# A change to a kernel

A Trainium2 kernel in raw Bass. Each change is traced through the code before it is run; then its result is given, and at the end why.

## The inputs

From the reference program:

~~~python
kernel_name = 'mk_dlrm_tower_d1_rec_r8_a99a77'
~~~

The reference program's inputs, by name, type and shape:

~~~text
dense_ctx: float32 [2048, 16]
ids: int32 [2048, 32]
tbl_0: float32 [125000, 64]
tbl_1: float32 [1000, 64]
tbl_2: float32 [1000, 64]
tbl_3: float32 [1000, 64]
tbl_4: float32 [12500, 64]
tbl_5: float32 [1250, 64]
tbl_6: float32 [12500, 64]
tbl_7: float32 [1250, 64]
tbl_8: float32 [1250, 64]
tbl_9: float32 [1000, 64]
tbl_10: float32 [1000, 64]
tbl_11: float32 [125000, 64]
tbl_12: float32 [12500, 64]
tbl_13: float32 [125000, 64]
tbl_14: float32 [12500, 64]
tbl_15: float32 [1000, 64]
tbl_16: float32 [1000, 64]
tbl_17: float32 [12500, 64]
tbl_18: float32 [12500, 64]
tbl_19: float32 [12500, 64]
tbl_20: float32 [1250, 64]
tbl_21: float32 [12500, 64]
tbl_22: float32 [1000, 64]
tbl_23: float32 [1000, 64]
tbl_24: float32 [1250, 64]
tbl_25: float32 [1000, 64]
tbl_26: float32 [1000, 64]
tbl_27: float32 [1000, 64]
tbl_28: float32 [1250, 64]
tbl_29: float32 [1250, 64]
tbl_30: float32 [1250, 64]
tbl_31: float32 [1000, 64]
W_top1: float32 [512, 512]
b_top1: float32 [512]
W_top2: float32 [512, 256]
b_top2: float32 [256]
W_top3: float32 [256, 1]
L0_rec_w: float32 [496, 64, 64]
~~~

## The kernel

This version passes the check below.

~~~python
from contextlib import ExitStack
import concourse.bass as bass
from concourse import mybir
BATCH, FIELDS, EMBED, CTX = 2048, 32, 64, 16
HID1, HID2 = 512, 256
P = 128
TILE = 512
TILES = BATCH // TILE
SUBS = TILE // P
DUOS = FIELDS // 2
PAIRS = FIELDS * (FIELDS - 1) // 2
def pair_index(i, j):
    return i * (FIELDS - 1) - i * (i - 1) // 2 + j - i - 1
ROUND = 4
BSTEPS = range(19, 3, -1)
BDUOS = slice(DUOS - ROUND, DUOS)
def order_chunks():
    chunks, ops, turned = [], [], []
    todo = []
    for i in range(FIELDS - 2, -1, -1):
        todo.append([i, (i + 1) // 2 + (i % 2 == 0), DUOS - 1 - (ROUND if i in BSTEPS else 0), i % 2 == 0])
    while todo:
        step = todo[0]
        if len(todo) == 2 and todo[1][2] > step[2]:
            step = todo[1]
        i, low, top, half = step
        c = len(chunks)
        due = BSTEPS[len(turned)] if len(turned) < len(BSTEPS) else -1
        if c % ROUND == 0 and i <= due:
            turned.append(c // ROUND)
            chunks += [(due, q, False) for q in range(DUOS - ROUND, DUOS)]
            ops += [(c, 2), (c + 2, 2)]
            continue
        if half and (c % 4 == 3 or top < low):
            chunks.append((i, i // 2, True))
            ops.append((c, 1))
            step[3] = False
        elif top == low or c % 4 == 3:
            chunks.append((i, top, False))
            ops.append((c, 1))
            step[2] -= 1
        else:
            chunks += [(i, top - 1, False), (i, top, False)]
            ops.append((c, 2))
            step[2] -= 2
        if step[2] < low and not step[3]:
            todo.remove(step)
    return chunks, ops, turned
CHUNKS, OPS, TURNED = order_chunks()
NTURN = len(TURNED)
NCHUNK = len(CHUNKS)
ROUNDS = NCHUNK // ROUND
KTILES = NCHUNK * 2 // P
ROUNDS_KT = ROUNDS // KTILES
assert NTURN == ROUNDS_KT
STRAIGHT = [r for r in range(ROUNDS) if r not in TURNED]
PLACE = {r: divmod(n, ROUNDS_KT) for n, r in enumerate(STRAIGHT)}
PLACE.update({r: (KTILES - 1, n) for n, r in enumerate(TURNED)})
LAST_OF_KT = [max(r for r in range(ROUNDS) if PLACE[r][0] == kt) for kt in range(KTILES)]
ZOUT = [0, 1, 3, 2]
STRAIGHT_THROUGH = [sum(x <= r for x in STRAIGHT) for r in range(ROUNDS)]
HALVES = [c for c, (_, _, half) in enumerate(CHUNKS) if half]
LAST_OF_STEP = {i: max(c for c, ch in enumerate(CHUNKS) if ch[0] == i) for i in range(FIELDS - 1)}
FIRST_OF_STEP = {i: min(c for c, ch in enumerate(CHUNKS) if ch[0] == i) for i in range(FIELDS - 1)}
LAST_OF_Q = [max(c for c, ch in enumerate(CHUNKS) if ch[1] == q) for q in range(DUOS)]
OPS_THROUGH = {}
for _n, (_c, _k) in enumerate(OPS):
    for _d in range(_k):
        OPS_THROUGH[_c + _d] = _n + 1
NOPS = len(OPS)
assert all(LAST_OF_STEP[_i] > LAST_OF_STEP[_i + 1] for _i in range(1, FIELDS - 2))
SLOT_PAIRS = 31
def order_groups():
    groups, cur = [], []
    for i in range(FIELDS - 2, -1, -1):
        if cur and sum(FIELDS - 1 - k for k in cur) + FIELDS - 1 - i > SLOT_PAIRS:
            groups.append(cur)
            cur = []
        cur.append(i)
    return groups + [cur]
GROUPS = order_groups()
NGROUP = len(GROUPS)
GROUP_OF = {i: g for g, steps in enumerate(GROUPS) for i in steps}
G_FIRST = [pair_index(steps[-1], steps[-1] + 1) for steps in GROUPS]
G_PAIRS = [sum(FIELDS - 1 - i for i in steps) for steps in GROUPS]
WSLOTS = 4
STAGES = 3
HALF_PAIRS = (SLOT_PAIRS + 1) // 2
WLEAD, DLEAD = 8, 4
assert NGROUP % WSLOTS == 0
MSLOTS = 4
LEVELS = 6
SUMS_FROM_DUO = 4
MLP_STEPS = HID1 // P + HID2 // P + 1
GATHERS = 16 * 2 * SUBS
def z_row(c, upper):
    r, g = divmod(c, ROUND)
    kt, s = PLACE[r]
    return kt * P + 32 * g + 2 * s + upper
def w1_rows():
    rows = [0] * (KTILES * P)
    for c, (i, q, half) in enumerate(CHUNKS):
        rows[z_row(c, 0)] = PAIRS + HALVES.index(c) if half else pair_index(i, 2 * q)
        rows[z_row(c, 1)] = pair_index(i, 2 * q + 1)
    return rows
FIRST_OF_DUO = {m: FIRST_OF_STEP[min(2 * m + 1, FIELDS - 2)] for m in range(DUOS)}
MLP_AFTER_ROUND = {0: 1, 1: 1, 2: 1, 3: 1, 4: 1, 5: 1, 6: 1}
TURN_ROUND = max(LAST_OF_KT[1] + 1, TURNED[-1] + SUBS + 2)
AHEAD = 3
def order_events(first, last):
    ev, duos, weights, blocks = [], [], [], []
    if first:
        ev += [(kind, g) for g in range(STAGES) for kind in ("whigh", "wlow")]
        for n in range(AHEAD):
            ev += [("duo", DUOS - 1 - n), ("split", DUOS - 1 - n)]
    else:
        blocks = [("mlp", n) for n in range(MLP_STEPS)]
    for m in range(DUOS - 1 - AHEAD, -1, -1):
        free = LAST_OF_STEP[2 * (m + MSLOTS)] // ROUND if m + MSLOTS < DUOS else -1
        soon = FIRST_OF_DUO[m] // ROUND - (DLEAD if first else 5)
        duos.append((max(free, soon), m))
    if not last:
        for m in range(DUOS - 1, DUOS - 1 - AHEAD, -1):
            duos.append((LAST_OF_Q[m] // ROUND, m - DUOS))
    if first:
        for g in range(STAGES, NGROUP):
            past = g - STAGES - 1 - WSLOTS
            free = LAST_OF_STEP[GROUPS[past][-1]] // ROUND if past >= 0 else -1
            weights.append((max(free, FIRST_OF_STEP[GROUPS[g][0]] // ROUND - WLEAD), g))
    split, low, busy = [], [], -2
    for r in range(-1, ROUNDS):
        if r >= 0:
            ev.append(("round", r))
            if r or not first:
                ev.append(("reduce", r - 1))
            if r == 0 and not first:
                ev.append(("zout", -1))
            for kt in (0, 1):
                if r - 1 == LAST_OF_KT[kt]:
                    ev.append(("zout", kt))
            if first and r - 1 == max(LAST_OF_KT[1], TURNED[-1]):
                ev.append(("zout", KTILES - 1))
            if not first and r == TURN_ROUND:
                ev += [("turn", 0), ("zout", KTILES - 1)]
            ev += split + low
            split, low = [], []
            if not first:
                for n in range(1, NTURN, 2):
                    if 0 <= r - TURNED[n] - 1 < SUBS:
                        ev.append(("sum", (n, r - TURNED[n] - 1)))
            for _ in range(MLP_AFTER_ROUND.get(r, 0) if blocks else 0):
                ev.append(blocks.pop(0))
        if duos and duos[0][0] <= r and r - busy >= (2 if duos[0][1] < 0 else 1) and not (first and split):
            busy = r
            m = duos.pop(0)[1]
            ev.append(("duo", m))
            split = [("split", m)]
        if weights and weights[0][0] <= r:
            g = weights.pop(0)[1]
            ev.append(("whigh", g))
            low = [("wlow", g)]
    return ev + split + low + [("duo", m) if k == 0 else ("split", m) for _, m in duos for k in (0, 1)]
def dlrm_tower(nc, const, ids, wsrc, w1, w2, w3, b1, b2, ctx_t, tables, out):
    F32, F32R, I32 = mybir.dt.float32, mybir.dt.float32r, mybir.dt.int32
    ALU, ACT = mybir.AluOpType, mybir.ActivationFunctionType
    SLOT, HALF = SLOT_PAIRS * EMBED, HALF_PAIRS * EMBED
    LOW, UP = slice(0, EMBED), slice(EMBED, P)
    with ExitStack() as stack:
        def sb(name, shape, dt=F32):
            return stack.enter_context(nc.sbuf_tensor(name, shape, dt))
        def sem(name):
            return stack.enter_context(nc.semaphore(name))
        const_sb = sb("const_sb", [P, const.shape[1]])
        ident = const_sb[:, 0:P]
        sel = const_sb[:, P:P + 62]
        half_sel = const_sb[:, P + 62:].rearrange("p (h n) -> p h n", n=32)
        idx = sb("idx", [P, FIELDS * SUBS], I32)
        emb = sb("emb", [P, DUOS, SUBS, P])
        e_t = sb("e_t", [P, DUOS, TILE])
        halves = sb("halves", [P, MSLOTS, 2, 2, TILE], F32R)
        w_sb = sb("w_sb", [P, WSLOTS, EMBED + SLOT], F32R)
        shared = sb("shared", [P, 2 * STAGES * HALF])
        raw_w, high_w = (shared[:, k * STAGES * HALF:(k + 1) * STAGES * HALF].rearrange("p (s n) -> p s n", s=STAGES)
                         for k in (0, 1))
        h1 = shared[:, 0:HID1 // P * TILE].rearrange("p (m n) -> p m n", n=TILE)
        turned_prod = shared[:, HID1 // P * TILE:][:, 0:2 * SUBS * TILE].rearrange("p (b s n) -> p b s n", b=2, s=SUBS)
        turned_z = sb("turned_z", [P, SUBS, P])
        h2 = sb("h2", [P, HID2 // P, TILE])
        prod = sb("prod", [P, 2 * ROUND, TILE])
        half_prod = sb("half_prod", [P, 2, TILE])
        z_sb = sb("z_sb", [P, KTILES, TILE])
        w1_sb = sb("w1_sb", [P, KTILES, HID1])
        w2_sb = sb("w2_sb", [P, HID1 // P, HID2])
        w3_sb = sb("w3_sb", [P, HID2 // P])
        b1_sb = sb("b1_sb", [P, HID1 // P])
        b2_sb = sb("b2_sb", [P, HID2 // P])
        y_sb = sb("y_sb", [1, TILE])
        w_split = nc.dram_tensor("w_split", [P, PAIRS * EMBED], F32)
        main_ps = stack.enter_context(nc.psum_tensor("main_ps", [P, ROUND, TILE], F32))
        z_ps = stack.enter_context(nc.psum_tensor("z_ps", [P, 2, TILE], F32))
        t_ps = stack.enter_context(nc.psum_tensor("t_ps", [P, TILE], F32))
        y_ps = stack.enter_context(nc.psum_tensor("y_ps", [P, TILE], F32))
        const_in = sem("const_in")
        mlp_in = sem("mlp_in")
        ctx_in = sem("ctx_in")
        idx_in = sem("idx_in")
        gathered = [sem(f"gathered{m}") for m in range(DUOS)]
        raw_in = [sem(f"raw_in{s}") for s in range(STAGES)]
        stored = [sem(f"stored{s}") for s in range(STAGES)]
        w_in = [sem(f"w_in{s}") for s in range(WSLOTS)]
        w_hi = sem("w_hi")
        w_lo = sem("w_lo")
        cleared = sem("cleared")
        transposed = sem("transposed")
        e_hi = sem("e_hi")
        e_kept = sem("e_kept")
        e_lo = sem("e_lo")
        moving = sem("moving")
        mains = sem("mains")
        products = sem("products")
        reduced = sem("reduced")
        pool_sums = sem("pool_sums")
        act_sums = sem("act_sums")
        turned = sem("turned")
        z_out = sem("z_out")
        mlp_ps = sem("mlp_ps")
        mlp_act = sem("mlp_act")
        y_out = sem("y_out")
        block = stack.enter_context(nc.Block())
        def duo_done(t, m):
            return DUOS * t + DUOS - m
        def w_columns(c):
            i, q, half = CHUNKS[c]
            g = GROUP_OF[i]
            p = pair_index(i, 2 * q + 1) - 1 - G_FIRST[g]
            return w_sb[:, g % WSLOTS, (p + 1) * EMBED:(p + 3) * EMBED]
        def w_turned(i):
            g = GROUP_OF[i]
            p = pair_index(i, 2 * (DUOS - ROUND)) - G_FIRST[g]
            return w_sb[:, g % WSLOTS, (p + 1) * EMBED:(p + 1 + 2 * ROUND) * EMBED]
        def rounds_reduced(t, r, first=False):
            if first:
                return r + 1
            return len(STRAIGHT) * t + NTURN + (STRAIGHT_THROUGH[r] if r >= 0 else
                                                STRAIGHT_THROUGH[r + ROUNDS] - len(STRAIGHT))
        def z_bank(kt, first):
            if kt == KTILES - 1:
                return y_ps[:, :] if first else z_ps[:, 0, :]
            return (z_ps[:, 0, :], z_ps[:, 1, :], y_ps[:, :])[kt]
        def turned_columns(n):
            return turned_z[:, :, :].rearrange("p s (g n u) -> p s g n u", g=ROUND, u=2)[:, :, :, n, :]
        def loop_bank(n):
            return (y_ps, z_ps[:, 1, :])[n % 2]
        def final_bank(n):
            return main_ps[:, n, :] if n < ROUND else (y_ps, t_ps, z_ps[:, 0, :])[n - ROUND]
        def group_halves(g):
            n = (G_PAIRS[g] + 1) // 2
            return n, ((LOW, G_FIRST[g], 0), (UP, G_FIRST[g] + G_PAIRS[g] - n, 2 * n - G_PAIRS[g]))
        @block.gpsimd
        def _(pool):
            def sum_turned(t, n):
                x = turned_prod[:, 0].rearrange("p s (v k) -> p s v k", k=EMBED)
                pool.wait_ge(products, NOPS * t + OPS_THROUGH[ROUND * TURNED[n] + ROUND - 1])
                for level in range(LEVELS):
                    w = EMBED >> (level + 1)
                    if level:
                        pool.wait_ge(pool_sums, LEVELS * (NTURN // 2 * (t - 1) + n // 2) + level)
                    if w > 1:
                        out, a, b = x[:, :, :, 0:w], x[:, :, :, 0:w], x[:, :, :, w:2 * w]
                    else:
                        out = turned_columns(n)
                        a, b = (x[:, :, :, k].rearrange("p s (g u) -> p s g u", u=2) for k in (0, 1))
                    nc.gpsimd.tensor_tensor(out, a, b, ALU.add).then_inc(pool_sums, 1)
            def tile(t, first):
                pool.dma_start(idx[:, :], ids[bass.ds(t, 1)].rearrange("a p n -> (a p) n")).then_inc(idx_in, 16)
                pool.wait_ge(idx_in, 16 * t + 16)
                pool.nop(nofuse=True)
                if not first:
                    pool.wait_ge(products, NOPS * (t - 1) + OPS_THROUGH[ROUND * TURNED[-1] + ROUND - 1])
                    pool.nop(nofuse=True)
                sums = list(range(0, NTURN, 2))
                for m in range(DUOS - 1, -1, -1):
                    if not first:
                        pool.wait_ge(transposed, duo_done(t - 1, m))
                        pool.nop(nofuse=True)
                    for odd in (1, 0):
                        f = 2 * m + odd
                        for s in range(SUBS):
                            pool.indirect_dma_start(
                                out=emb[:, m, s, odd * EMBED:(odd + 1) * EMBED], out_offset=None, in_=tables[f],
                                in_offset=bass.IndirectOffsetOnAxis(ap=idx[:, f * SUBS + s:f * SUBS + s + 1], axis=0),
                            ).then_inc(gathered[m], 16)
                    if not first and m <= SUMS_FROM_DUO:
                        sum_turned(t, sums.pop(0))
                if not first:
                    for n in sums:
                        sum_turned(t, n)
                for m in range(DUOS):
                    pool.wait_ge(gathered[m], GATHERS * (t + 1))
            tile(0, True)
            with pool.Fori(1, TILES) as t:
                tile(t, False)
        @block.sync
        def _(sp):
            def load_raw(g):
                if g >= STAGES:
                    sp.wait_ge(stored[g % STAGES], 4 * 16 * (g // STAGES))
                n, parts = group_halves(g)
                for rows, first, _ in parts:
                    sp.dma_start(raw_w[rows, g % STAGES, 0:n * EMBED], wsrc[:, first * EMBED:(first + n) * EMBED])\
                      .then_inc(raw_in[g % STAGES], 16)
            def store_split(g):
                n, parts = group_halves(g)
                for made, dst_rows, src in ((w_hi, LOW, high_w), (w_lo, UP, raw_w)):
                    sp.wait_ge(made, g + 1)
                    for rows, first, skip in parts:
                        sp.dma_start(w_split[dst_rows, (first + skip) * EMBED:(first + n) * EMBED],
                                     src[rows, g % STAGES, skip * EMBED:n * EMBED])\
                          .then_inc(stored[g % STAGES], 16)
            def load_ctx(t, first):
                if not first:
                    sp.wait_ge(reduced, rounds_reduced(t, HALVES[-1] // ROUND - ROUNDS))
                for n in range(2):
                    sp.dma_start(half_prod[0:CTX, n, :], ctx_t[:, bass.ds(t * TILE, TILE)]).then_inc(ctx_in, 16)
            sp.sem_inc(y_out, 16)
            load_raw(0)
            sp.dma_start(const_sb[:, :], const).then_inc(const_in, 16)
            for g in range(1, STAGES):
                load_raw(g)
            sp.wait_ge(cleared, 1)
            load_ctx(0, True)
            def load_split(t, g, first=False):
                if g >= WSLOTS or not first:
                    prev_t, prev_g = (t, g - WSLOTS) if g >= WSLOTS else (t - 1, g - WSLOTS + NGROUP)
                    sp.wait_ge(mains, NCHUNK * prev_t + LAST_OF_STEP[GROUPS[prev_g][-1]] + 1)
                cols = slice(G_FIRST[g] * EMBED, (G_FIRST[g] + G_PAIRS[g]) * EMBED)
                sp.dma_start(w_sb[:, g % WSLOTS, EMBED:EMBED + G_PAIRS[g] * EMBED].bitcast(F32), w_split[:, cols])\
                  .then_inc(w_in[g % WSLOTS], 16)
            for g in range(NGROUP):
                store_split(g)
                if g + STAGES < NGROUP:
                    load_raw(g + STAGES)
                sp.wait_ge(stored[g % STAGES], 4 * 16 * (g // STAGES + 1))
                load_split(0, g, first=True)
                if g == 8:
                    for dst, src in ((w1_sb, w1), (w2_sb, w2)):
                        sp.dma_start(dst[:, :, :], src).then_inc(mlp_in, 16)
                    for dst, src in ((w3_sb, w3), (b1_sb, b1), (b2_sb, b2)):
                        sp.dma_start(dst[:, :], src).then_inc(mlp_in, 16)
            def store_y(t):
                sp.wait_ge(mlp_act, MLP_STEPS * (t + 1) + 1)
                sp.dma_start(out[:, bass.ds(t * TILE, TILE)], y_sb[:, :]).then_inc(y_out, 16)
            with sp.Fori(1, TILES) as t:
                for g in range(NGROUP):
                    load_split(t, g)
                    if g == WSLOTS - 2:
                        load_ctx(t, False)
                    if g == WSLOTS + 1:
                        store_y(t - 1)
            store_y(TILES - 1)
            sp.wait_ge(y_out, 16 * (TILES + 1))
        @block.tensor
        def _(pe):
            def transpose_duo(t, m):
                pe.wait_ge(gathered[m], GATHERS * (t + 1))
                for s in range(SUBS):
                    last = nc.tensor.transpose(t_ps[:, s * P:(s + 1) * P], emb[:, m, s, :], ident)
                last.then_inc(transposed, 1)
            def main_products(t, r, first):
                for c in range(ROUND * r, ROUND * r + ROUND):
                    i, q, half = CHUNKS[c]
                    if c == FIRST_OF_STEP[i]:
                        pe.wait_ge(moving, FIELDS * t + FIELDS - i)
                        g = GROUP_OF[i]
                        if i == GROUPS[g][0]:
                            pe.wait_ge(w_in[g % WSLOTS], 16 * (t * (NGROUP // WSLOTS) + g // WSLOTS + 1))
                    if c >= ROUND:
                        pe.wait_ge(products, NOPS * t + OPS_THROUGH[c - ROUND])
                    elif not first:
                        pe.wait_ge(products, NOPS * (t - 1) + OPS_THROUGH[c - ROUND + NCHUNK])
                    m, odd = divmod(i, 2)
                    if r in TURNED and not first:
                        b, cols = c % ROUND, w_turned(i)
                        for part in range(2):
                            ins = nc.tensor.matmul(main_ps[:, b, :], halves[:, m % MSLOTS, odd, part, b * P:(b + 1) * P],
                                                   cols, start=(part == 0), stop=(part == 1))
                        ins.then_inc(mains, 1)
                        continue
                    nc.tensor.matmul(main_ps[:, c % ROUND, :], w_columns(c), halves[:, m % MSLOTS, odd, 0, :],
                                     start=True, stop=False)
                    nc.tensor.matmul(main_ps[:, c % ROUND, :], w_columns(c), halves[:, m % MSLOTS, odd, 1, :],
                                     start=False, stop=True).then_inc(mains, 1)
            def reduce_round(t, r, first=False):
                if r in TURNED and not first:
                    return
                kt, s = PLACE[r]
                if s == 0 and kt == 0 and not first:
                    pe.wait_ge(z_out, KTILES * t - 1)
                if s == 0 and kt == 1 and not first:
                    pe.wait_ge(mlp_act, MLP_STEPS * t + 1)
                if s == 0 and kt == 2:
                    pe.wait_ge(z_out, KTILES * t + (3 if first else 1))
                bank = z_bank(kt, first)
                pe.wait_ge(products, NOPS * t + OPS_THROUGH[ROUND * r + ROUND - 1])
                for g in range(ROUND):
                    c = ROUND * r + g
                    if CHUNKS[c][2]:
                        h = HALVES.index(c)
                        if h < 2:
                            pe.wait_ge(ctx_in, 32 * (t + 1))
                        which, what = half_sel[:, h, :], half_prod[:, h % 2, :]
                    else:
                        which, what = sel[:, 30 - 2 * s:62 - 2 * s], prod[:, c % (2 * ROUND), :]
                    last = nc.tensor.matmul(bank[32 * g:32 * g + 32, :], which, what,
                                            start=(s == 0), stop=(s == ROUNDS_KT - 1))
                last.then_inc(reduced, 1)
            def turn_sums(t):
                pe.wait_ge(z_out, KTILES * t + 1)
                pe.wait_ge(act_sums, NTURN // 2 * t)
                pe.wait_ge(pool_sums, LEVELS * NTURN // 2 * t)
                for s in range(SUBS):
                    last = nc.tensor.transpose(z_bank(KTILES - 1, False)[:, s * P:(s + 1) * P], turned_z[:, s, :], ident)
                last.then_inc(turned, 1)
            def mlp(t, n, bank, in_loop):
                if n == 0:
                    pe.wait_ge(z_out, KTILES * (t + 1))
                layer = 0 if n < HID1 // P else HID1 // P if n < MLP_STEPS - 1 else n
                pe.wait_ge(mlp_act, MLP_STEPS * t + 1 + max(layer, n - 1 if in_loop else 0))
                if n < HID1 // P:
                    w, x, m = w1_sb, z_sb, n
                elif n < MLP_STEPS - 1:
                    w, x, m = w2_sb, h1, n - HID1 // P
                else:
                    for k in range(HID2 // P):
                        last = nc.tensor.matmul(bank[0:1, :], w3_sb[:, k:k + 1], h2[:, k, :],
                                                start=(k == 0), stop=(k == HID2 // P - 1))
                    last.then_inc(mlp_ps, 1)
                    return
                for k in range(KTILES):
                    last = nc.tensor.matmul(bank[:, :], w[:, k, m * P:(m + 1) * P], x[:, k, :],
                                            start=(k == 0), stop=(k == KTILES - 1))
                last.then_inc(mlp_ps, 1)
            def tile(t, first=False, last=False):
                for kind, n in order_events(first, last):
                    if kind == "duo":
                        at, m = (t, n) if n >= 0 else (t + 1, n + DUOS)
                        if not (first and n == DUOS - 1):
                            pe.wait_ge(e_lo, duo_done(at, m) - 1)
                        transpose_duo(at, m)
                    elif kind == "round":
                        main_products(t, n, first)
                    elif kind == "reduce":
                        reduce_round(t, n, first) if n >= 0 else reduce_round(t - 1, ROUNDS - 1)
                    elif kind == "turn":
                        turn_sums(t)
                    elif kind == "mlp":
                        mlp(t - 1, n, loop_bank(n), True)
            pe.wait_ge(const_in, 16)
            pe.wait_ge(cleared, 2)
            tile(0, first=True)
            pe.wait_ge(mlp_in, 5 * 16)
            with pe.Fori(1, TILES - 1) as t:
                tile(t)
            tile(TILES - 1, last=True)
            reduce_round(TILES - 1, ROUNDS - 1)
            for n in range(MLP_STEPS):
                mlp(TILES - 1, n, final_bank(n), False)
        @block.vector
        def _(dve):
            nc.vector.memset(half_prod[LOW, :, :], 0.0).then_inc(cleared, 1)
            nc.vector.memset(w_sb[:, :, 0:EMBED].bitcast(F32), 0.0).then_inc(cleared, 1)
            def low_weights(g):
                dve.wait_ge(w_hi, g + 1)
                raw = raw_w[:, g % STAGES, 0:group_halves(g)[0] * EMBED]
                high = high_w[:, g % STAGES, 0:group_halves(g)[0] * EMBED]
                nc.vector.tensor_tensor(raw, raw, high, ALU.subtract).then_inc(w_lo, 1)
            def low_duo(t, m):
                dve.wait_ge(e_hi, duo_done(t, m))
                dve.wait_ge(e_kept, duo_done(t, m))
                nc.vector.tensor_tensor(halves[:, m % MSLOTS, 0, 1, :], t_ps[:, :],
                                        halves[:, m % MSLOTS, 0, 0, :].bitcast(F32), ALU.subtract).then_inc(e_lo, 1)
            def multiply(t, r, first):
                for c, k in OPS:
                    if c // ROUND != r:
                        continue
                    i, q, half = CHUNKS[c]
                    dve.wait_ge(mains, NCHUNK * t + c + k)
                    if half:
                        before = HALVES.index(c) - 2
                        if before >= 0:
                            dve.wait_ge(reduced, rounds_reduced(t, HALVES[before] // ROUND, first))
                        elif not first:
                            dve.wait_ge(reduced, rounds_reduced(t, HALVES[before] // ROUND - ROUNDS))
                        nc.vector.tensor_tensor(half_prod[UP, HALVES.index(c) % 2, :], main_ps[UP, c % ROUND, :],
                                                e_t[UP, q, :], ALU.mult).then_inc(products, 1)
                        continue
                    if r in TURNED and not first:
                        n = TURNED.index(r)
                        if n >= 2:
                            done = NTURN // 2 * (t - 1) + n // 2
                            dve.wait_ge(*((act_sums, done) if n % 2 else (pool_sums, LEVELS * done)))
                        a = c % ROUND
                        pairs = turned_prod[:, n % 2, a:a + k, :].rearrange("p s (q n) -> p s q n", n=P)
                        sums = main_ps[:, a:a + k, :].rearrange("p s (q n) -> p s q n", n=P)
                        rows = emb[:, BDUOS, a:a + k, :].rearrange("p q s n -> p s q n")
                        nc.vector.tensor_tensor(pairs, sums, rows, ALU.mult).then_inc(products, 1)
                        continue
                    if r >= 2 or not first:
                        dve.wait_ge(reduced, rounds_reduced(t, r - 2, first))
                    a, s = c % ROUND, c % (2 * ROUND)
                    nc.vector.tensor_tensor(prod[:, s:s + k, :], main_ps[:, a:a + k, :], e_t[:, q:q + k, :],
                                            ALU.mult).then_inc(products, 1)
            def tile(t, first=False, last=False):
                for kind, n in order_events(first, last):
                    if kind == "wlow":
                        low_weights(n)
                    elif kind == "split":
                        low_duo(*((t, n) if n >= 0 else (t + 1, n + DUOS)))
                    elif kind == "round":
                        multiply(t, n, first)
            tile(0, first=True)
            with dve.Fori(1, TILES - 1) as t:
                tile(t)
            tile(TILES - 1, last=True)
        @block.scalar
        def _(act):
            def copy(dst, src):
                return nc.scalar.activation(dst, src, ACT.Copy)
            def high_weights(g):
                act.wait_ge(raw_in[g % STAGES], 2 * 16 * (g // STAGES + 1))
                n = group_halves(g)[0] * EMBED
                copy(high_w[:, g % STAGES, 0:n].bitcast(F32R), raw_w[:, g % STAGES, 0:n]).then_inc(w_hi, 1)
            def high_duo(t, m, first):
                act.wait_ge(transposed, duo_done(t, m))
                if m + MSLOTS < DUOS:
                    act.wait_ge(mains, NCHUNK * t + LAST_OF_STEP[2 * (m + MSLOTS)] + 1)
                elif not first:
                    act.wait_ge(mains, NCHUNK * (t - 1) + LAST_OF_STEP[2 * (m + MSLOTS - DUOS)] + 1)
                copy(halves[:, m % MSLOTS, 0, 0, :], t_ps[:, :]).then_inc(e_hi, 1)
                if not first:
                    act.wait_ge(products, NOPS * (t - 1) + OPS_THROUGH[LAST_OF_Q[m]])
                copy(e_t[:, m, :], t_ps[:, :]).then_inc(e_kept, 1)
            def spread_duo(t, m):
                act.wait_ge(e_lo, duo_done(t, m))
                even, odd = halves[:, m % MSLOTS, 0], halves[:, m % MSLOTS, 1]
                for rows in (LOW, UP):
                    last = copy(odd[rows], even[UP].bitcast(F32))
                last.then_inc(moving, 1)
                act.wait_ge(moving, FIELDS * t + FIELDS - 1 - 2 * m)
                copy(even[UP], even[LOW].bitcast(F32)).then_inc(moving, 1)
            def z_tile(t, kt, first=False):
                if kt == KTILES - 1 and not first:
                    act.wait_ge(turned, t)
                else:
                    act.wait_ge(reduced, rounds_reduced(t, LAST_OF_KT[kt], first))
                if kt == 0 and not first:
                    act.wait_ge(mlp_ps, MLP_STEPS * (t - 1) + HID1 // P)
                copy(z_sb[:, kt, :], z_bank(kt, first)).then_inc(z_out, 1)
            def sum_turned(t, n, s):
                if s == 0:
                    act.wait_ge(products, NOPS * t + OPS_THROUGH[ROUND * TURNED[n] + ROUND - 1])
                for v in range(2 * ROUND):
                    x = turned_prod[:, 1, s, v * EMBED:(v + 1) * EMBED]
                    col = 32 * (v // 2) + 2 * n + v % 2
                    last = nc.scalar.activation(x, x, ACT.Copy, accum_out=turned_z[:, s, col:col + 1])
                if s == SUBS - 1:
                    last.then_inc(act_sums, 1)
            def mlp(t, n, bank):
                act.wait_ge(mlp_ps, MLP_STEPS * t + n + 1)
                if n < HID1 // P:
                    ins = nc.scalar.activation(h1[:, n, :], bank[:, :], ACT.Relu, bias=b1_sb[:, n:n + 1])
                elif n < MLP_STEPS - 1:
                    m = n - HID1 // P
                    ins = nc.scalar.activation(h2[:, m, :], bank[:, :], ACT.Relu, bias=b2_sb[:, m:m + 1])
                else:
                    act.wait_ge(y_out, 16 * (t + 1))
                    ins = copy(y_sb[:, :], bank[0:1, :])
                ins.then_inc(mlp_act, 1)
            def tile(t, first=False, last=False):
                for kind, n in order_events(first, last):
                    if kind == "whigh":
                        high_weights(n)
                    elif kind == "duo" and n >= 0:
                        high_duo(t, n, first)
                    elif kind == "duo":
                        high_duo(t + 1, n + DUOS, False)
                    elif kind == "split":
                        spread_duo(*((t, n) if n >= 0 else (t + 1, n + DUOS)))
                    elif kind == "zout":
                        z_tile(t, n, first) if n >= 0 else z_tile(t - 1, ZOUT[-1])
                    elif kind == "sum":
                        sum_turned(t, *n)
                    elif kind == "mlp":
                        mlp(t - 1, n, loop_bank(n))
            act.sem_inc(mlp_act, 1)
            tile(0, first=True)
            act.wait_ge(mlp_in, 5 * 16)
            with act.Fori(1, TILES - 1) as t:
                tile(t)
            tile(TILES - 1, last=True)
            z_tile(TILES - 1, ZOUT[-1])
            for n in range(MLP_STEPS):
                mlp(TILES - 1, n, final_bank(n))
def kernel(**inputs):
    import numpy as np
    import concourse.bacc as bacc
    from concourse.bass_utils import run_bass_kernel_spmd
    nc = bacc.Bacc("TRN2", target_bir_lowering=False, num_devices=1)
    const = np.zeros((P, P + 62 + 32 * CTX), np.float32)
    const[:, :P] = np.eye(P, dtype=np.float32)
    const[:EMBED, P + 30] = 1
    const[EMBED:, P + 31] = 1
    for h, c in enumerate(HALVES):
        s = PLACE[c // ROUND][1]
        const[h, P + 62 + 32 * h + 2 * s] = 1
        const[EMBED:, P + 62 + 32 * h + 2 * s + 1] = 1
    a = {k: np.asarray(v) for k, v in inputs.items()}
    arrays = {
        "const": const,
        "ids": a["ids"].reshape(TILES, SUBS, P, FIELDS).transpose(0, 2, 3, 1).reshape(TILES, P, FIELDS * SUBS),
        "w": a["L0_rec_w"].transpose(1, 0, 2).reshape(EMBED, PAIRS * EMBED),
        "w1": a["W_top1"][w1_rows()].reshape(KTILES, P, HID1).transpose(1, 0, 2),
        "w2": a["W_top2"].reshape(HID1 // P, P, HID2).transpose(1, 0, 2),
        "w3": a["W_top3"].reshape(HID2 // P, P).T,
        "b1": a["b_top1"].reshape(HID1 // P, P).T,
        "b2": a["b_top2"].reshape(HID2 // P, P).T,
        "ctx": a["dense_ctx"].T,
    }
    for f in range(FIELDS):
        arrays[f"tbl_{f}"] = a[f"tbl_{f}"]
    arrays = {f"in_{k}": np.ascontiguousarray(v) for k, v in arrays.items()}
    ap = {k: nc.dram_tensor(k, v.shape, mybir.dt.from_np(v.dtype), kind="ExternalInput").ap()
          for k, v in arrays.items()}
    out = nc.dram_tensor("out_y", (1, BATCH), mybir.dt.float32, kind="ExternalOutput").ap()
    dlrm_tower(nc, ap["in_const"], ap["in_ids"], ap["in_w"], ap["in_w1"], ap["in_w2"], ap["in_w3"], ap["in_b1"],
               ap["in_b2"], ap["in_ctx"], [ap[f"in_tbl_{f}"] for f in range(FIELDS)], out)
    r = run_bass_kernel_spmd(nc, [arrays], core_ids=[0])
    return r.results[0]["out_y"].reshape(BATCH, 1)
~~~

## The check

Each version is built for the chip and then run in the instruction-level simulator with its race detector on. The run must end, and the outputs must be finite and agree with the reference within bounds. A version can fail by a data race, a semaphore race, a deadlock, NaN or inf, wrong values, a read of memory that it has not written, or a refusal by the build. The simulator fills memory that was never written with NaN and refuses most reads of bytes that still belong to an earlier tile.

## Change 1, to the kernel above

~~~diff
--- before.py
+++ after.py
@@ -12,39 +12,38 @@
 def pair_index(i, j):
     return i * (FIELDS - 1) - i * (i - 1) // 2 + j - i - 1
 ROUND = 4
-BSTEPS = range(19, 3, -1)
-BDUOS = slice(DUOS - ROUND, DUOS)
+TURN = [(i, 12) for i in (20, 18, 16, 15, 13, 12, 10, 9, 8, 7, 6)] + [(i, 8) for i in (5, 4, 3, 2, 1)]
 def order_chunks():
     chunks, ops, turned = [], [], []
-    todo = []
+    todo = {}
     for i in range(FIELDS - 2, -1, -1):
-        todo.append([i, (i + 1) // 2 + (i % 2 == 0), DUOS - 1 - (ROUND if i in BSTEPS else 0), i % 2 == 0])
+        blocks = [q for step, q in TURN if step == i]
+        todo[i] = [q for q in range(DUOS - 1, i // 2 + (i % 2) - 1, -1)
+                   if not any(b <= q < b + ROUND for b in blocks)]
     while todo:
-        step = todo[0]
-        if len(todo) == 2 and todo[1][2] > step[2]:
-            step = todo[1]
-        i, low, top, half = step
-        c = len(chunks)
-        due = BSTEPS[len(turned)] if len(turned) < len(BSTEPS) else -1
-        if c % ROUND == 0 and i <= due:
+        i = next(iter(todo))
+        if len(todo) == 2 and todo[0][0] > todo[1][0]:
+            i = 0
+        c, left = len(chunks), todo[i]
+        if c % ROUND == 0 and len(turned) < len(TURN) and i <= TURN[len(turned)][0]:
+            step, block = TURN[len(turned)]
             turned.append(c // ROUND)
-            chunks += [(due, q, False) for q in range(DUOS - ROUND, DUOS)]
+            chunks += [(step, q, False) for q in range(block, block + ROUND)]
             ops += [(c, 2), (c + 2, 2)]
             continue
-        if half and (c % 4 == 3 or top < low):
-            chunks.append((i, i // 2, True))
+        half = i % 2 == 0 and left[-1] == i // 2
+        if half and (c % 4 == 3 or len(left) == 1):
+            chunks.append((i, left.pop(), True))
             ops.append((c, 1))
-            step[3] = False
-        elif top == low or c % 4 == 3:
-            chunks.append((i, top, False))
+        elif len(left) == 1 + half or c % 4 == 3 or left[1] != left[0] - 1:
+            chunks.append((i, left.pop(0), False))
             ops.append((c, 1))
-            step[2] -= 1
         else:
-            chunks += [(i, top - 1, False), (i, top, False)]
+            chunks += [(i, left[1], False), (i, left[0], False)]
             ops.append((c, 2))
-            step[2] -= 2
-        if step[2] < low and not step[3]:
-            todo.remove(step)
+            del left[:2]
+        if not left:
+            del todo[i]
     return chunks, ops, turned
 CHUNKS, OPS, TURNED = order_chunks()
 NTURN = len(TURNED)
@@ -90,7 +89,7 @@
 assert NGROUP % WSLOTS == 0
 MSLOTS = 4
 LEVELS = 6
-SUMS_FROM_DUO = 4
+SUMS_AFTER_DUO = (5, 2)
 MLP_STEPS = HID1 // P + HID2 // P + 1
 GATHERS = 16 * 2 * SUBS
 def z_row(c, upper):
@@ -234,19 +233,17 @@
             g = GROUP_OF[i]
             p = pair_index(i, 2 * q + 1) - 1 - G_FIRST[g]
             return w_sb[:, g % WSLOTS, (p + 1) * EMBED:(p + 3) * EMBED]
-        def w_turned(i):
+        def w_turned(i, q):
             g = GROUP_OF[i]
-            p = pair_index(i, 2 * (DUOS - ROUND)) - G_FIRST[g]
+            p = pair_index(i, 2 * q) - G_FIRST[g]
             return w_sb[:, g % WSLOTS, (p + 1) * EMBED:(p + 1 + 2 * ROUND) * EMBED]
         def rounds_reduced(t, r, first=False):
             if first:
                 return r + 1
             return len(STRAIGHT) * t + NTURN + (STRAIGHT_THROUGH[r] if r >= 0 else
                                                 STRAIGHT_THROUGH[r + ROUNDS] - len(STRAIGHT))
-        def z_bank(kt, first):
-            if kt == KTILES - 1:
-                return y_ps[:, :] if first else z_ps[:, 0, :]
-            return (z_ps[:, 0, :], z_ps[:, 1, :], y_ps[:, :])[kt]
+        def z_bank(kt):
+            return (z_ps[:, 0, :], z_ps[:, 1, :], z_ps[:, 0, :], y_ps[:, :])[kt]
         def turned_columns(n):
             return turned_z[:, :, :].rearrange("p s (g n u) -> p s g n u", g=ROUND, u=2)[:, :, :, n, :]
         def loop_bank(n):
@@ -275,11 +272,11 @@
                 pool.dma_start(idx[:, :], ids[bass.ds(t, 1)].rearrange("a p n -> (a p) n")).then_inc(idx_in, 16)
                 pool.wait_ge(idx_in, 16 * t + 16)
                 pool.nop(nofuse=True)
-                if not first:
-                    pool.wait_ge(products, NOPS * (t - 1) + OPS_THROUGH[ROUND * TURNED[-1] + ROUND - 1])
-                    pool.nop(nofuse=True)
                 sums = list(range(0, NTURN, 2))
                 for m in range(DUOS - 1, -1, -1):
+                    readers = [r for r, (_, q) in zip(TURNED, TURN) if q == m - ROUND + 1]
+                    if readers and not first:
+                        pool.wait_ge(products, NOPS * (t - 1) + OPS_THROUGH[ROUND * readers[-1] + ROUND - 1])
                     if not first:
                         pool.wait_ge(transposed, duo_done(t - 1, m))
                         pool.nop(nofuse=True)
@@ -290,7 +287,7 @@
                                 out=emb[:, m, s, odd * EMBED:(odd + 1) * EMBED], out_offset=None, in_=tables[f],
                                 in_offset=bass.IndirectOffsetOnAxis(ap=idx[:, f * SUBS + s:f * SUBS + s + 1], axis=0),
                             ).then_inc(gathered[m], 16)
-                    if not first and m <= SUMS_FROM_DUO:
+                    if not first and m in SUMS_AFTER_DUO:
                         sum_turned(t, sums.pop(0))
                 if not first:
                     for n in sums:
@@ -380,7 +377,7 @@
                         pe.wait_ge(products, NOPS * (t - 1) + OPS_THROUGH[c - ROUND + NCHUNK])
                     m, odd = divmod(i, 2)
                     if r in TURNED and not first:
-                        b, cols = c % ROUND, w_turned(i)
+                        b, cols = c % ROUND, w_turned(i, CHUNKS[ROUND * r][1])
                         for part in range(2):
                             ins = nc.tensor.matmul(main_ps[:, b, :], halves[:, m % MSLOTS, odd, part, b * P:(b + 1) * P],
                                                    cols, start=(part == 0), stop=(part == 1))
@@ -395,12 +392,12 @@
                     return
                 kt, s = PLACE[r]
                 if s == 0 and kt == 0 and not first:
-                    pe.wait_ge(z_out, KTILES * t - 1)
+                    pe.wait_ge(z_out, KTILES * t)
                 if s == 0 and kt == 1 and not first:
                     pe.wait_ge(mlp_act, MLP_STEPS * t + 1)
                 if s == 0 and kt == 2:
-                    pe.wait_ge(z_out, KTILES * t + (3 if first else 1))
-                bank = z_bank(kt, first)
+                    pe.wait_ge(z_out, KTILES * t + 1)
+                bank = z_bank(kt)
                 pe.wait_ge(products, NOPS * t + OPS_THROUGH[ROUND * r + ROUND - 1])
                 for g in range(ROUND):
                     c = ROUND * r + g
@@ -419,7 +416,7 @@
                 pe.wait_ge(act_sums, NTURN // 2 * t)
                 pe.wait_ge(pool_sums, LEVELS * NTURN // 2 * t)
                 for s in range(SUBS):
-                    last = nc.tensor.transpose(z_bank(KTILES - 1, False)[:, s * P:(s + 1) * P], turned_z[:, s, :], ident)
+                    last = nc.tensor.transpose(z_bank(KTILES - 1)[:, s * P:(s + 1) * P], turned_z[:, s, :], ident)
                 last.then_inc(turned, 1)
             def mlp(t, n, bank, in_loop):
                 if n == 0:
@@ -502,7 +499,8 @@
                         a = c % ROUND
                         pairs = turned_prod[:, n % 2, a:a + k, :].rearrange("p s (q n) -> p s q n", n=P)
                         sums = main_ps[:, a:a + k, :].rearrange("p s (q n) -> p s q n", n=P)
-                        rows = emb[:, BDUOS, a:a + k, :].rearrange("p q s n -> p s q n")
+                        duos = slice(TURN[n][1], TURN[n][1] + ROUND)
+                        rows = emb[:, duos, a:a + k, :].rearrange("p q s n -> p s q n")
                         nc.vector.tensor_tensor(pairs, sums, rows, ALU.mult).then_inc(products, 1)
                         continue
                     if r >= 2 or not first:
@@ -555,7 +553,7 @@
                     act.wait_ge(reduced, rounds_reduced(t, LAST_OF_KT[kt], first))
                 if kt == 0 and not first:
                     act.wait_ge(mlp_ps, MLP_STEPS * (t - 1) + HID1 // P)
-                copy(z_sb[:, kt, :], z_bank(kt, first)).then_inc(z_out, 1)
+                copy(z_sb[:, kt, :], z_bank(kt)).then_inc(z_out, 1)
             def sum_turned(t, n, s):
                 if s == 0:
                     act.wait_ge(products, NOPS * t + OPS_THROUGH[ROUND * TURNED[n] + ROUND - 1])
~~~

### Trace

1. Hunks in order.
- `TURN`, `order_chunks`: the turned blocks become 11 at duo 12 and 5 at duo 8. `CHUNKS`, `OPS` and `TURNED` are rebuilt.
- `SUMS_AFTER_DUO = (5, 2)`: places Pool sums among gathers.
- `w_turned(i, q)`: weight columns follow the block.
- `z_bank`: kt 2 moves to `z_ps` bank 0, kt 3 to `y_ps` in every tile.
- Pool gathers: one `products` wait becomes two, at m=15 and m=11, with one nop fewer.
- `reduce_round`: kt 0 waits `z_out` 4t, kt 2 waits 4t+1.
- `turn_sums`, `z_tile`: the new bank. DVE: `emb` rows from `TURN[n][1]`.

2. Totals. Even steps give 16-i/2 chunks and odd ones 16-(i+1)/2, so 136+120=256. That gives 64 rounds, KTILES 4 and ROUNDS_KT 16. `TURN` holds 11+5=16, so `assert NTURN == ROUNDS_KT` holds.

3. Chunk order by hand. Steps 30..21 use c=0..29. Step 20 puts q=11 at 30 and its half at 31. At c=32 the current step is 19<=20, so round 8 is turned. Step 19 takes 36..41. Step 18 takes 42,43, then turned round 11, then its half at 48. Step 17 takes 49..55, round 14 is turned for 16, and round 16 for 15. Step 14 takes 72..80. Then come round 21 (13), 23 (12), 28 (10), 31 (9), 33 (8), 36 (7), 39 (6), 43 (5), 46 (4), 49 (3) and 53 (2).

4. Tail. Step 2 ends with its half at 224. Step 1 takes 225,226; then `todo[0][0]`=15 > 13, so step 0 takes its half at 227. At c=228 round 57 is turned for (1,8). The steps then alternate: 0 at 232, 1 at 234, 0 at 236, 238, 240, 1 at 242, 0 at 244, 1 at 246, 0 at 248, 1 at 250, 0 at 252, 1 at 254, 0 at 255. No pair crosses a round. In step 5 the gap 12 to 7 is caught by `left[1] != left[0] - 1`.

5. Does the `LAST_OF_STEP` assertion hold? Samples: step 21:29, 20:35, 19:41, 18:48, 17:55, 2:224, 1:254. It rises throughout. Step 0 ends at 255, so the waits on even steps for `halves` cover the odd ones too.

6. Do the late events still occur? `TURNED[-1]`=57, so `TURN_ROUND` = max(43, 57+4+2) = 63, the last index of 64. The event is emitted, with no room to spare. In tile 0 kt 3's `zout` comes at r=58. `LAST_OF_KT` is 19 and 42 for kt 0 and 1, so `z_out` order is 0,1,3,2, matching `ZOUT`. Act sums for n=15 fall at r=58..61, before the turn.

7. Next-tile duos: `LAST_OF_Q` for 15, 14, 13 is 233, 232, 237, rounds 58, 58, 59. With spacing two they pop at 58, 60, 62, and the last split is at 63. Duo 13's slot also needs `mains` through step 2's 224, which is ready.

8. PSUM `z_ps` bank 0: kt 0 writes it, then kt 2. At kt 2's first matmul `wait_ge(z_out, 4t+1)` means kt 0 was copied. The next tile's kt 0 waits 4t, which includes `zout -1`, the copy of kt 2. Can that block? PE issues `reduce -1` at r=0 and Act copies at r=0, while kt 0 starts at r=1, so it proceeds.

9. `y_ps`: the loop MLP uses it for n=0,2,4,6, while the turn writes it at r=63 with only `z_out` 4t+1 named. Is MLP 6's copy ordered first? On the same PE queue kt 1's first reduce waits `mlp_act` 7t+1, which is every MLP step of t-1. In the other direction, mlp 0 waits `z_out` 4(t+1) for its own t-1, so kt 3's copy is over. In tile 0 kt 3 accumulates in otherwise unused `y_ps`. The final `y_ps` and `z_ps` banks likewise follow all four copies.

10. `emb` overwrites. DVE reads duos 12..15 in turned rounds up to 39 and duos 8..11 up to 57. In the gather loop `q == m - ROUND + 1` matches m=15 (readers through 39) and m=11 (through 57). Pool issues m=14..12 and 10..8 after those waits. The first wait lost its own nop, but the `transposed` wait and `pool.nop(nofuse=True)` still lie between it and the DMA.

11. Are duos 8..11 in `emb` before DVE reads them? PE waited on `gathered[m]` to transpose them and issues round 43 later; PE matmuls complete in program order, and DVE waits on `mains`.

12. Pool cycle? Sum 0 follows gather 5 and needs round 8 of tile t, which uses duos 8 and up, all issued already. Sum 2 follows gather 2. Sums through n=14 need round 53. PE asks for tile t+1's duo 15 only at r=58, and its gather waits just for round 39. The gather of m=11 needs round 57, but PE in tile t asks only for duos 15..13. No cycle appears.

13. Turned scratch reuse: n>=2 waits for the sums of n-2. n=0 and n=1 of the next tile follow PE's turn, which waited `act_sums` 8t and `pool_sums` 48t. The same chain protects `turned_z`.

14. Halves sit at 0,3,8,15,24,31,48,63,80,99,120,143,168,195,224,227. No h and h-2 share a round, so the `reduced` waits can be met. None lies in a turned round.

15. Weights: the groups are 30-24, 23-21, 20-19, 18-17, 16-15, then single steps, 20 in all. Each `free` round (g=11: 55//4=13) precedes its use. `pair_index(i, 2q)` plus eight pairs stays inside the step, since 24>20 and 16>5.

16. Values: product slot g holds duo block+g, sums go to column 32g+2n+u, and `z_row` gives 384+32g+2n+upper with `pair_index(i, 2q)`. These agree, and the `emb` rows use the same block. Operand ranks are unchanged.

17. Weighing: no fault was found. The riskiest new access is the turn's write to `y_ps`, closed by `pe.wait_ge(mlp_act, MLP_STEPS * t + 1)`. Next is the gather over duos 8..11, closed by the m=11 wait. The version is expected to pass.

Verdict before the run: it passes the check (chance of passing: 88 in 100).

### Result

The version passed the check.

## Why change 1 passed

A near version deadlocked:

~~~text
DeadlockException: Deadlock detected!
simulate(): machine quiescent with 5 timeline(s) still parked — deadlock:
  Core 0: PE waits for ACT, ACT waits for PE.
  The program has branches, so an instruction said to be still to come may never run.
  Core 0: PE is stuck at I-2442 (EventSemaphore, just before kernel.py:413): z_out (Sem144) is 2 and must be >= 3. ACT I-7788 (Activation, kernel.py:528) would add 1, but comes 14 instructions after I-7766, where ACT is stuck; 9 more instructions would add to it.
[cut]
~~~

From that version to this one:

~~~diff
--- before.py
+++ after.py
@@ -243,8 +243,6 @@
             return len(STRAIGHT) * t + NTURN + (STRAIGHT_THROUGH[r] if r >= 0 else
                                                 STRAIGHT_THROUGH[r + ROUNDS] - len(STRAIGHT))
-        def z_bank(kt, first):
-            if kt == KTILES - 1:
-                return y_ps[:, :] if first else z_ps[:, 0, :]
-            return (z_ps[:, 0, :], z_ps[:, 1, :], y_ps[:, :])[kt]
+        def z_bank(kt):
+            return (z_ps[:, 0, :], z_ps[:, 1, :], z_ps[:, 0, :], y_ps[:, :])[kt]
         def turned_columns(n):
             return turned_z[:, :, :].rearrange("p s (g n u) -> p s g n u", g=ROUND, u=2)[:, :, :, n, :]
@@ -395,10 +393,10 @@
                 kt, s = PLACE[r]
                 if s == 0 and kt == 0 and not first:
-                    pe.wait_ge(z_out, KTILES * t - 1)
+                    pe.wait_ge(z_out, KTILES * t)
                 if s == 0 and kt == 1 and not first:
                     pe.wait_ge(mlp_act, MLP_STEPS * t + 1)
                 if s == 0 and kt == 2:
-                    pe.wait_ge(z_out, KTILES * t + (3 if first else 1))
-                bank = z_bank(kt, first)
+                    pe.wait_ge(z_out, KTILES * t + 1)
+                bank = z_bank(kt)
                 pe.wait_ge(products, NOPS * t + OPS_THROUGH[ROUND * r + ROUND - 1])
                 for g in range(ROUND):
@@ -419,5 +417,5 @@
                 pe.wait_ge(pool_sums, LEVELS * NTURN // 2 * t)
                 for s in range(SUBS):
-                    last = nc.tensor.transpose(z_bank(KTILES - 1, False)[:, s * P:(s + 1) * P], turned_z[:, s, :], ident)
+                    last = nc.tensor.transpose(z_bank(KTILES - 1)[:, s * P:(s + 1) * P], turned_z[:, s, :], ident)
                 last.then_inc(turned, 1)
             def mlp(t, n, bank, in_loop):
@@ -556,5 +554,5 @@
                 if kt == 0 and not first:
                     act.wait_ge(mlp_ps, MLP_STEPS * (t - 1) + HID1 // P)
-                copy(z_sb[:, kt, :], z_bank(kt, first)).then_inc(z_out, 1)
+                copy(z_sb[:, kt, :], z_bank(kt)).then_inc(z_out, 1)
             def sum_turned(t, n, s):
                 if s == 0:
~~~

The easiest place to break is the start of kt 2 in tile 0. Turned rounds now reach round 57, while kt 2 starts at round 44. In tile 0 turned rounds are reduced as straight ones into kt 3's bank, so kt 3 is still open then.

In the near version, tile 0 put kt 2 and kt 3 both in `y_ps`. So kt 2 waited for `z_out` 3, the copy of kt 3. That copy is emitted after round 57 and waits for PE's reduction of it, which stands behind PE's own wait. The message shows this: `z_out` is 2 and must be 3, and the add at I-7788, likely kt 3's copy, comes 14 instructions after ACT's stop at I-7766. Which PE increment ACT awaits there is not printed.

Here `z_bank` gives kt 2 `z_ps[:, 0, :]`, shared only with the finished kt 0 (and, after the last tile, with the final MLP step), so `pe.wait_ge(z_out, KTILES * t + 1)` suffices. In tile 0 kt 3 keeps `y_ps`. The next tile's kt 0 must then follow kt 2's copy, hence `KTILES * t`. The turn into `y_ps` follows all MLP copies through kt 1's `mlp_act` wait. The rule comes from the code: a queue must not wait for an increment that depends on its own later instructions. The old kernel's turned steps ended at step 4, and its kt 3 closed early enough there.

On a chip. No chip run of this version is shown, and a pass in the simulator leaves that open.

The trace in hindsight. The forecast was right. Steps 6, 8 and 9 decided it: `z_out` order 0,1,3,2, kt 2's wait of 4t+1, and the turn ordered after the MLP copies. The turned rounds, groups and `LAST_OF_KT` values 19 and 42 recount correctly.

Step 9: "with only `z_out` 4t+1 named" is false; `turn_sums` also waits for `act_sums` and `pool_sums`, as step 13 says. Step 12: "its gather waits just for round 39" is false; it also waits for `idx_in` and `transposed`.

The pass bears out, in the simulator, that steps 8 and 12 found no cycle. No step rested on left-out lines. The trace did not spell out why kt 2 and kt 3 must have separate banks in tile 0.

To carry over. When work is rescheduled so that two PSUM accumulation groups are open at once, recheck which bank each uses in the first and in the looped tiles, and that every bank-release wait depends only on instructions earlier in the waiting queue.
